# A change to a kernel

A Trainium2 kernel in raw Bass. Each change is traced through the code before it is run; then its result is given, and at the end why.

## The inputs

From the reference program:

~~~python
kernel_name = 'mk_xattn_ffn_d2_seqx_r4_fc6c06'
~~~

The reference program's inputs, by name, type and shape:

~~~text
x: float32 [128, 128, 256]
ctx_1024: float32 [128, 128, 256]
mask_1x1xSxS2_ik1: int32 [1, 1, 128, 128]
L0_xattn_w_q: float32 [256, 256]
L0_xattn_b_q: float32 [256]
L0_xattn_w_k: float32 [256, 256]
L0_xattn_b_k: float32 [256]
L0_xattn_w_v: float32 [256, 256]
L0_xattn_b_v: float32 [256]
L0_xattn_w_o: float32 [256, 256]
L0_xattn_b_o: float32 [256]
L0_ffn_Wg: float32 [256, 8]
L0_ffn_bg: float32 [8]
L0_ffn_W1: float32 [8, 256, 1024]
L0_ffn_b1: float32 [8, 1024]
L0_ffn_W2: float32 [8, 1024, 256]
L0_ffn_b2: float32 [8, 256]
L1_xattn_Wv: float32 [16, 16]
L1_xattn_Wk: float32 [16, 16]
L1_xattn_Wq: float32 [16, 16]
L1_xattn_Wo: float32 [256, 256]
L1_xattn_bo: float32 [256]
L1_ffn_W_fc: float32 [1024, 256]
L1_ffn_W_proj: float32 [256, 1024]
~~~

## The kernel

This version passes the check below. Parts that the changes do not touch are left out, as marked.

~~~python
from contextlib import ExitStack
import concourse.bass as bass
from concourse import mybir
F32 = mybir.dt.float32
F16 = mybir.dt.float16
BF16 = mybir.dt.bfloat16
I32 = mybir.dt.int32
U32 = mybir.dt.uint32
ALU = mybir.AluOpType
ACT = mybir.ActivationFunctionType
AX = mybir.AxisListType
P = 128
S = 128
D = 256
KB = D // P
HEADS = 16
DK = D // HEADS
PAIR = 2
QB = HEADS // 2
EXP = 8
HID = 1024
HB = HID // P
EPS = 1e-5
LN_X, CTX_X, W_X, QK_X, Y_X, H_X = 10, 6, 8, 6, 6, 6
# ... lines 25 to 40 stand in the diff
    def __init__(self, sem, per=1, count=None):
        self.sem, self.per, self.count = sem, per, count
    def wait(self, eng, unit, k=None):
        k = self.per if k is None else k
        v = unit.no * self.per + k
        if unit.static:
            if self.count is not None:
                v = min(v, self.count * self.per)
            if v <= 0:
                return
        eng.wait_ge(self.sem, v)
class DmaSig:
    def __init__(self, sems, n=1):
        self.sems, self.n = sems, n
    def inc(self, dma, unit):
        dma.then_inc(self.sems[unit.slot], 16)
    def wait(self, eng, unit):
        if unit.static and unit.no < 0:
            return
        eng.wait_ge(self.sems[unit.slot], (unit.turn + 1) * (16 * self.n))
# ... lines 61 to 80 stand in the diff
        for lag, task in tasks:
            if s - lag < count:
                task(Unit(0, s - lag))
# ... lines 84 to 103 stand in the diff
    def sb(self, name, shape, dt):
        return self.ctx.enter_context(self.nc.sbuf_tensor(f"{self.stage}_{name}", shape, dt))
    def ps(self, name):
        return self.ctx.enter_context(self.nc.psum_tensor(f"{self.stage}_{name}", [P, 512], F32))
    def sem(self, name):
        self.whole.sems.append(self.nc.alloc_semaphore(name=f"{self.stage}_{name}"))
        return self.whole.sems[-1]
# ... lines 111 to 113 left out
    def sig(self, name, per=1, count=None):
        return Sig(self.sem(name), per, count)
    def dsig(self, name, n=1):
        return DmaSig([self.sem(f"{name}_a"), self.sem(f"{name}_b")], n)
def three_passes(eng, out, l_hi, l_lo, r_hi, r_lo, start, stop):
    eng.matmul(out, l_hi, r_hi, start=start, stop=False)
    eng.matmul(out, l_hi, r_lo, start=False, stop=False)
    return eng.matmul(out, l_lo, r_hi, start=False, stop=stop)
def constants(nc, k, io):
    c = {}
    c["ident"] = k.sb("ident", [P, P], F32)
    c["identb"] = k.sb("identb", [P, P], BF16)
    c["sel"] = k.sb("sel", [P, HEADS, P], BF16)
    c["ones10"] = k.sb("ones10", [2, D], F16)
    c["ones6"] = k.sb("ones6", [2, D], F16)
    c["minus_half"] = k.sb("minus_half", [P, PAIR], F32)
    s = k.sem("s_const")
    with nc.Block() as block:
        @block.gpsimd
        def _(g):
# ... lines 134 to 141 left out
            for m in ("ident", "identb"):
                g.affine_select(out=c[m][:, :], in_=c[m][:, :], compare_op=ALU.not_equal, fill=1.0,
                                base=0, pattern=[[-1, P]], channel_multiplier=1).then_inc(s, 1)
# ... lines 145 to 153 left out
def prepare_weights(nc, k, c, mats, rows):
    out = {}
    jobs = []
    for name, w, tr in mats:
        n_out, n_in = (w.shape[0], w.shape[1]) if tr else (w.shape[1], w.shape[0])
        hi = k.sb(f"{name}_hi", [P, n_in // P, n_out], F16)
        lo = k.sb(f"{name}_lo", [P, n_in // P, n_out], F16)
# ... lines 161 to 163 left out
    with ExitStack() as tmp:
        kk = Kit(nc, tmp, f"{k.stage}_tmp", k.whole)
        bank = [kk.ps(f"prep_ps{i}") for i in range(2)]
# ... lines 167 to 191 left out
        with nc.Block() as block:
# ... lines 193 to 217 left out
            def _(act):
                act.wait_ge(s_ld, 16 * len(loads))
                for n, (kind, raw, ib, ob, nb, hi, lo, _l) in enumerate(ordered):
# ... lines 221 to 223 left out
                    else:
                        src = raw[:, ib, :]
                    act.activation(hi, src, ACT.Copy, scale=p2(W_X)).then_inc(s_hi, 1)
                for name, b in rows:
                    raw, parts, dst = rrow[name]
                    act.activation(parts[:, 0, :], raw[:, :], ACT.Copy, scale=p2(W_X)).then_inc(s_hi, 1)
            @block.vector
            def _(v):
                v.wait_ge(s_ld, 16 * len(loads))
                for n, (kind, raw, ib, ob, nb, hi, lo, _l) in enumerate(ordered):
                    v.wait_ge(s_hi, n + 1)
                    src = bank[n % 2][:, 0:nb * P] if kind == "t" else raw[:, ib, :]
                    v.scalar_tensor_tensor(out=lo, in0=src, scalar=p2(W_X), in1=hi, op0=ALU.mult,
                                           op1=ALU.subtract).then_inc(s_lo, 1)
                for n, (name, b) in enumerate(rows):
                    raw, parts, dst = rrow[name]
# ... lines 240 to 244 left out
class Norm:
# ... lines 246 to 251 left out
        self.xn = [k.sb(f"{name}_xn{i}", [P, PAIR, D], F32) for i in range(2)]
        self.s_st = k.sig(f"{name}_s_st", PAIR)
        self.s_mv = k.sig(f"{name}_s_mv", PAIR)
        self.s_ve = k.sig(f"{name}_s_ve")
# ... lines 256 to 266 left out
    def rstd(self, g, u):
        s = u.slot
        self.s_mv.wait(g, u)
        self.s_xn.wait(g, u.back(2))
        settle(g, self.ticks_g)
        g.tensor_scalar(self.ve[s][:, :], self.mv[s][:, :, 1], EPS, p2(-2 * LN_X), ALU.add,
                        ALU.mult).then_inc(self.s_ve.sem, 1)
        self.s_ve.wait(g, u)
        g.tensor_tensor(self.rs[s][:, :], self.ve[s][:, :], self.c["minus_half"][:, :],
                        ALU.pow).then_inc(self.s_rs.sem, 1)
    def apply(self, v, u, x):
        s = u.slot
        self.s_rs.wait(v, u)
        for a in range(PAIR):
            v.tensor_scalar(self.xn[s][:, a, :], x[:, a, :], self.mv[s][:, a, 0:1],
                            self.rs[s][:, a:a + 1], ALU.subtract, ALU.mult).then_inc(self.s_xn.sem, 1)
def transpose_pair(pe, bank, x, ident):
    for kb in range(KB):
        for a in range(PAIR):
# ... lines 286 to 291 stand in the diff
    units = n_seq // PAIR
    exp_scale = p2(-2 * QK_X) * (DK ** -0.5 if first else D ** -0.5)
    x_in, x_out, h_out = (io["x"], io["x1"], io["h"]) if first else (io["x2"], io["x3"], io["h3"])
    ctx = ExitStack()
# ... lines 296 to 310 stand in the diff
        mT = two("mT", [P, PAIR, S], BF16)
        pt = [k.sb(f"pt{i}", [P, CH, S], F32) for i in range(4)]
        yE = two("yE", [P, PAIR, 512], F32)
        rec = two("rec", [P, PAIR, HEADS], F32)
        yn = two("yn", [P, PAIR, D], F32)
        yT = two("yT", [P, 2, KB, PAIR * S], F16)
        x1 = two("x1", [P, PAIR, D], F32)
        hT = two("hT", [P, 2, KB, PAIR * S], F16)
# ... lines 319 to 321 left out
        qkd = [nc.dram_tensor(f"qk_scratch{int(first)}{i}", (4, D, PAIR * S), F16, kind="Internal").ap() for i in range(2)]
        ring = [k.ps(f"ring{i}") for i in range(3)]
        sb_ = [k.ps(f"score{i}") for i in range(2)]
# ... lines 325 to 353 stand in the diff
        with nc.Block() as block:
            @block.sync
            def _(sp):
                def load(u):
                    s = u.slot
                    ln0.s_xn.wait(sp, u.back(2))
                    d_x.inc(sp.dma_start(xin[s][:, :, :], xv[u.no]), u)
                    (s_tc if first else s_ve).wait(sp, u.back(2))
                    d_c.inc(sp.dma_start(cin[s][:, :, :], cv[u.no]), u)
                def store_x1(u):
                    s_x1.wait(sp, u)
                    d_x1.inc(sp.dma_start(x1v[u.no], x1[u.slot][:, :, :]), u)
                def store_h(u):
                    s_hl.wait(sp, u)
                    s_hh.wait(sp, u)
                    d_h.inc(sp.dma_start(h_out[u.no], hT[u.slot][:, :, :, :]), u)
                def reload_x(u):
                    s_x1.wait(sp, u.back(2))
                    d_xr.inc(sp.dma_start(xr[u.slot][:, :, :], xv[u.no]), u)
                def store_ct(u):
# ... lines 374 to 400 stand in the diff
                    d_h.wait(sp, last)
                    if first:
                        d_ct.wait(sp, last)
                if first:
                    sp.wait_ge(s_idx, 1)
                    sp.dma_start(idx_d, i8[0:n_seq, 0:2]).then_inc(s_idxd, 16)
# ... lines 407 to 417 stand in the diff
                    s_mx.wait(p, u)
                    s_mt.wait(p, u.back(2))
                    settle(p, ticks_g)
                    part = [m3[s][:, :, 16 * i:16 * i + 16] for i in range(PARTS)]
# ... lines 422 to 429 left out
                    then(p.tensor_tensor(nm[s][:, :, :], nm[s][:, :, :], part[0], ALU.subtract))
                    then(p.tensor_copy(part[1], nm[s][:, :, :]))
                    then(p.tensor_tensor(nm[s][:, :, :], nm[s][:, :, :], part[1], ALU.subtract))
                    then(p.tensor_copy(part[2], nm[s][:, :, :]))
# ... lines 434 to 461 stand in the diff
                            three_passes(pe, o, hi[:, kb, mb * P:(mb + 1) * P], lo[:, kb, mb * P:(mb + 1) * P],
                                         x[:, 0, kb, :], x[:, 1, kb, :], kb == 0, False)
                        m = pe.matmul(o, w[bias][:, mb * P:(mb + 1) * P], ones[:, :], start=False, stop=True)
# ... lines 465 to 471 stand in the diff
                        m = three_passes(pe, ring[2][:, kb * 256:(kb + 1) * 256], hi[:, 0, :], lo[:, 0, :],
                                         x[:, 0, kb, :], x[:, 1, kb, :], True, True)
# ... lines 474 to 480 stand in the diff
                        for kb in range(KB):
                            three_passes(pe, o, x[:, 0, kb, at], x[:, 1, kb, at], hi[:, kb, :], lo[:, kb, :],
                                         kb == 0, False)
                        m = pe.matmul(o, ones[:, 0:S], w[bias][:, :], start=False, stop=True)
# ... lines 485 to 500 stand in the diff
                    rows = slice(64 * hh, 64 * hh + 3 * DK)
# ... lines 502 to 513 stand in the diff
                                          skip_group_check=True)
                        m.then_inc(s_s.sem, 1)
# ... lines 516 to 523 stand in the diff
                def score_t(n):
                    a, ch = n // CHUNKS, n % CHUNKS
                    hh, g4 = ch // 2, ch % 2
                    rows = slice(64 * hh, 64 * hh + 3 * DK)
                    at = slice(a * S, (a + 1) * S)
                    def go(u):
                        s_e.wait(pe, u, n - 1)
                        s_mte.wait(pe, u)
# ... lines 532 to 538 stand in the diff
                                      skip_group_check=True)
                        for j in range(CH):
                            m = pe.matmul(o[:, j, :], c["sel"][rows, 8 * hh + 4 * g4 + j, :], mT[u.slot][rows, a, :],
                                          start=False, stop=j == CH - 1, skip_group_check=True)
                        m.then_inc(s_st.sem, 1)
                    return go
                def av(n):
                    a, ch = n // CHUNKS, n % CHUNKS
                    hh, g4 = ch // 2, ch % 2
                    def go(u):
                        s_e.wait(pe, u, n + 1)
                        if n == 0:
                            s_ve.wait(pe, u)
                        if ch == 0:
# ... lines 553 to 589 stand in the diff
                        at = slice(a * S, (a + 1) * S)
                        for kb in range(KB):
                            three_passes(pe, out, hT[u.slot][:, 0, kb, at], hT[u.slot][:, 1, kb, at], hi[:, kb, :],
# ... lines 593 to 640 stand in the diff
                        s_st.wait(act, u, n + 1)
                        s_av.wait(act, u, n - 3)
                        act.activation(pt[n % 4][:, :, :], tb[n % 2][:, :].rearrange("p (j n) -> p j n", j=CH),
                                       ACT.Exp, scale=exp_scale).then_inc(s_e.sem, 1)
                    return go
                def copy_y(a):
                    def go(u):
                        s_av.wait(act, u, CHUNKS * (a + 1))
                        s_yt.wait(act, u.back(2), a + 1)
                        act.activation(yE[u.slot][:, a, :], avb[:, :], ACT.Copy).then_inc(s_ye.sem, 1)
                    return go
                def copy_gate(u):
                    s_g.wait(act, u)
# ... lines 654 to 686 stand in the diff
                def norm0(u):
                    s_tx.wait(v, u.back(2))
                    ln0.apply(v, u, xin[u.slot])
                def add_x(u):
                    s_o.wait(v, u)
# ... lines 692 to 698 stand in the diff
                    s_x1.wait(v, u)
                    ln1.stats(v, u, x1[u.slot])
                def norm1(u):
                    s_t1.wait(v, u.back(2))
                    ln1.apply(v, u, x1[u.slot])
                def row_max(n):
                    a, ch = n // CHUNKS, n % CHUNKS
                    def go(u):
                        s_s.wait(v, u, n + 1)
                        if n == 0:
                            s_m3.wait(v, u.back(2))
                        v.tensor_reduce(mx[u.slot][:, a, CH * ch:CH * ch + CH],
                                        sb_[n % 2][:, :].rearrange("p (j n) -> p j n", j=CH), AX.X,
                                        ALU.max).then_inc(s_mx.sem, 1)
                    return go
                def norm_y(a):
# ... lines 715 to 722 stand in the diff
                        v.tensor_tensor(yn[u.slot][:, a, :].rearrange("p (b hh d) -> p hh b d", hh=2, d=DK),
                                        y[:, :, 0:DK].rearrange("p (hh b) d -> p hh b d", hh=2),
                                        r.to_broadcast([P, 2, QB, DK]), ALU.mult).then_inc(s_yn.sem, 1)
                    return go
                def top(u):
                    s_gl.wait(v, u)
                    s_gt.wait(v, u.back(2))
                    settle(v, ticks_v)
                    for a in range(PAIR):
                        v.max(g8[u.slot][:, a, :], gl[u.slot][:, a, :]).then_inc(s_g8.sem, 1)
                    s_g8.wait(v, u)
# ... lines 734 to 744 stand in the diff
        e = kk.sb("gate_e", [P, n_seq], F32)
        d = kk.sb("gate_d", [P, n_seq], F32)
        s = kk.sem("s_gate")
        with nc.Block() as block:
            @block.vector
            def _(v):
                v.tensor_tensor(d[:, :], top[:, :, 1], top[:, :, 0], ALU.subtract).then_inc(s, 1)
# ... lines 752 to 756 left out
                v.tensor_scalar(gate[:, :, 0], d[:, :], p2(-H_X - W_X), None, ALU.mult).then_inc(s, 1)
                v.wait_ge(s, 5)
                v.tensor_tensor(gate[:, :, 1], gate[:, :, 0], e[:, :], ALU.mult).then_inc(s, 1)
            @block.scalar
            def _(act):
                act.wait_ge(s, 1)
                act.activation(e[:, :], d[:, :], ACT.Exp).then_inc(s, 1)
def prepare_experts(nc, k, c, io, idx_d, n_seq):
# ... lines 765 to 772 left out
    with ExitStack() as tmp:
        kk = Kit(nc, tmp, f"{k.stage}_expert", k.whole)
        raw = [kk.sb(f"expert_raw{i}", [P, KB * HID], F32) for i in range(3)]
        b1r = kk.sb("b1_raw", [EXP * HB, P], F32)
        bank = kk.ps("b1_ps")
        s_ld = [kk.sem(f"expert_ld{i}") for i in range(3)]
        s_hi, s_lo, s_b, s_t, s_i = (kk.sem(f"expert_{x}") for x in ("hi", "lo", "b", "t", "i"))
        def view(i, name):
            return raw[i % 3][:, :].rearrange("p (b n) -> p b n", b=KB if name == "w1" else HB)
        with nc.Block() as block:
            @block.sync
            def _(sp):
# ... lines 785 to 792 left out
            def _(pe):
# ... lines 794 to 796 left out
            def _(act):
# ... lines 798 to 801 left out
            def _(v):
# ... lines 803 to 810 left out
def experts(nc, k0, c, w, io, n_seq, gate):
    units = n_seq // PAIR
    NC = PAIR * 2 * 2
    with ExitStack() as ctx:
        k = Kit(nc, ctx, f"{k0.stage}_loop", k0.whole)
        two = lambda name, shape, dt: [k.sb(f"{name}{i}", shape, dt) for i in range(2)]
        hT = two("moe_h", [P, 2, KB, PAIR * S], F16)
# ... lines 818 to 820 left out
        NH = 4
        hf = [k.sb(f"hf{i}", [P, 4, S], F32) for i in range(NH)]
        hh = [k.sb(f"hh{i}", [P, 4, S], F16) for i in range(NH)]
# ... lines 824 to 826 left out
        d_h, d_x, d_o = k.dsig("m_h"), k.dsig("m_x"), k.dsig("m_o")
# ... lines 828 to 957 left out
        kk = Kit(nc, tmp, f"{k.stage}_shared", k.whole)
        bd = [kk.sb(f"bd{i}", [P, P], F32) for i in range(3)]
        wo = kk.sb("wo_raw2", [P, KB, D], F32)
# ... lines 961 to 964 left out
        s_z, s_ld, s_mk, s_pe, s_v, s_a = (kk.sem(f"sh_{x}") for x in ("z", "ld", "mk", "pe", "v", "a"))
# ... lines 966 to 1013 left out
                v.scalar_tensor_tensor(out=w["wo"][1][:, :, :], in0=v4(b3[:, :]), scalar=p2(W_X),
                                       in1=w["wo"][0][:, :, :], op0=ALU.mult, op1=ALU.subtract)
# ... lines 1016 to 1018 left out
F_X = 4
def spiking(nc, k0, c, w, io, n_seq):
    units = n_seq // PAIR
    NC = HB // 2
# ... lines 1023 to 1025 left out
        two = lambda name, shape, dt: [k.sb(f"{name}{i}", shape, dt) for i in range(2)]
        hT = two("sp_h", [P, 2, KB, PAIR * S], F16)
# ... lines 1028 to 1037 left out
        d_h, d_x, d_o = k.dsig("p_h"), k.dsig("p_x"), k.dsig("p_o")
        s_m1, s_r, s_q, s_hi, s_lo, s_m2 = (k.sig(f"p_{n}", NC) for n in "m1 r q hi lo m2".split())
# ... lines 1040 to 1108 left out
                def copy_y(u):
                    s_m2.wait(act, u)
                    s_out.wait(act, u.back(2))
                    act.activation(y[u.slot][:, :, :], yb[u.slot][:, :].rearrange("p (a n) -> p a n", a=PAIR), ACT.Copy,
                                   scale=p2(-F_X - W_X)).then_inc(s_y.sem, 1)
# ... lines 1114 to 1165 left out
def build(nc, io, n_seq=128):
    with ExitStack() as ctx:
        k = Kit(nc, ctx, "all")
        c = constants(nc, k, io)
        for name in ("x1", "x2", "x3"):
            io[name] = nc.dram_tensor(f"{name}_scratch", (n_seq, S, D), F32, kind="Internal").ap()
        for name in ("h", "h3"):
            io[name] = nc.dram_tensor(f"{name}_scratch", (n_seq // PAIR, P, 2, KB, PAIR * S), F16, kind="Internal").ap()
        io["ct"] = nc.dram_tensor("ct_scratch", (n_seq // PAIR, 2, D, PAIR * S), F16, kind="Internal").ap()
        idx_d = nc.dram_tensor("idx_scratch", (n_seq, 2), U32, kind="Internal").ap()
        top = k.sb("top", [P, n_seq, 2], F32)
        gate = k.sb("gate", [P, n_seq, 2], F32)
# ... lines 1178 to 1204 left out
def kernel(**inputs):
# ... lines 1206 to 1209 left out
    arrays, io = {}, {}
    short = {"ctx_1024": "ctx", "mask_1x1xSxS2_ik1": "mask"}
    for name, value in inputs.items():
# ... lines 1213 to 1217 left out
        io[key] = nc.dram_tensor(f"in_{key}", a.shape, mybir.dt.from_np(a.dtype), kind="ExternalInput").ap()
    n_seq = io["x"].shape[0]
    io["out"] = nc.dram_tensor("out_x", tuple(io["x"].shape), F32, kind="ExternalOutput").ap()
# ... lines 1221 to 1223 left out
~~~

## The check

Each version is built for the chip and then run in the instruction-level simulator with its race detector on. The run must end, and the outputs must be finite and agree with the reference within bounds. A version can fail by a data race, a semaphore race, a deadlock, NaN or inf, wrong values, a read of memory that it has not written, or a refusal by the build. The simulator fills memory that was never written with NaN and refuses most reads of bytes that still belong to an earlier tile.

## Change 1, to the kernel above

~~~diff
--- before.py
+++ after.py
@@ -25,16 +25,16 @@
 PARTS = 3
 CHUNKS = 4
 CH = 4
+LOOP = 4
 def p2(e):
     return float(2.0 ** e)
 class Unit:
     def __init__(self, base, off):
         self.base, self.off = base, off
-        self.slot = off % 2
-        static = isinstance(base, int)
-        self.no = 2 * base + off if static else base * 2 + off
-        self.turn = base + off // 2
-        self.static = static
+        self.slot, self.slot4 = off % 2, off % 4
+        self.static = isinstance(base, int)
+        self.no = base * LOOP + off
+        self.turn = base * (LOOP // 2) + off // 2
     def back(self, lag):
         return Unit(self.base, self.off - lag)
 class Sig:
@@ -61,20 +61,20 @@
 def settle(eng, ticks):
     eng.sem_inc(ticks, 1)
 def run_steps(eng, tasks, count, depth):
-    peel = depth + 2 + depth % 2
+    peel = -(-(depth + 2) // LOOP) * LOOP
     if count <= peel:
         for s in range(count + depth):
             for lag, task in tasks:
                 if 0 <= s - lag < count:
                     task(Unit(0, s - lag))
         return
-    assert count % 2 == 0
+    assert count % LOOP == 0
     for s in range(peel):
         for lag, task in tasks:
             if s - lag >= 0:
                 task(Unit(0, s - lag))
-    with eng.Fori(peel // 2, count // 2) as i:
-        for k in range(2):
+    with eng.Fori(peel // LOOP, count // LOOP) as i:
+        for k in range(LOOP):
             for lag, task in tasks:
                 task(Unit(i, k - lag))
     for s in range(count, count + depth):
@@ -84,20 +84,17 @@
 class Bank:
     def __init__(self, users, count):
         self.users, self.count = users, count
-    def wait(self, eng, n, unit):
-        step_off = unit.off + self.users[n][0]
-        for d in range(1, 1 + 8 * len(self.users)):
-            m = n - d
-            lag, freed, k = self.users[m % len(self.users)]
-            if lag == 9999:
-                continue
-            before = Unit(unit.base, step_off + m // len(self.users) - lag)
+        self.at = {u[0]: i for i, u in enumerate(users)}
+    def wait(self, eng, name, unit):
+        n = self.at[name]
+        step = unit.off + self.users[n][1]
+        for m in range(n - 1, n - 1 - 8 * len(self.users), -1):
+            _, lag, freed, k = self.users[m % len(self.users)]
+            before = Unit(unit.base, step + m // len(self.users) - lag)
             if unit.static and not 0 <= before.off < self.count:
                 continue
             freed.wait(eng, before, k)
             return
-def split_dma(eng, dst, src):
-    return eng.dma_start(dst, src)
 class Kit:
     def __init__(self, nc, ctx, stage, whole=None):
         self.nc, self.ctx, self.stage, self.whole, self.sems = nc, ctx, stage, whole or self, []
@@ -286,6 +283,11 @@
             at = (kb * PAIR + a) * P
             m = pe.transpose(bank[:, at:at + P], x[:, a, kb * P:(kb + 1) * P], ident)
     return m
+T_FIRST = 5
+def lag_t(n):
+    return 4 if n < T_FIRST else 5
+def slot_of(buffers, u):
+    return buffers[u.slot if len(buffers) == 2 else u.slot4]
 def v4(t):
     return t.rearrange("p (b n) -> p b n", b=KB)
 def attention(nc, k0, c, w, io, n_seq, first, glog_top=None, idx_d=None):
@@ -296,15 +298,16 @@
     with ctx:
         k = Kit(nc, ctx, f"{k0.stage}_loop", k0.whole)
         two = lambda name, shape, dt: [k.sb(f"{name}{i}", shape, dt) for i in range(2)]
+        four = lambda name, shape, dt: [k.sb(f"{name}{i}", shape, dt) for i in range(4)]
         xin = two("xin", [P, PAIR, D], F32)
         cin = two("cin", [P, PAIR, D], F32)
         xr = two("xr", [P, PAIR, D], F32)
         xT = two("xT", [P, 2, KB, PAIR * S], F16)
-        cT = two("cT", [P, 2, KB, PAIR * S], F16)
+        cT = four("cT", [P, 2, KB, PAIR * S], F16)
         qk = two("qk", [P, 4, KB, PAIR * S], F16)
-        qS = two("qS", [P, QB, PAIR * S], F16)
-        kS = two("kS", [P, QB, PAIR * S], F16)
-        vx = two("vx", [P, PAIR, HEADS, 2 * DK], F32)
+        qS = four("qS", [P, QB, PAIR * S], F16)
+        kS = four("kS", [P, QB, PAIR * S], F16)
+        vx = four("vx", [P, PAIR, HEADS, 2 * DK], F32)
         mx = two("mx", [P, PAIR, HEADS], F32)
         nm = two("nm", [P, PAIR, HEADS], F32)
         m3 = two("m3", [P, PAIR, P], BF16)
@@ -325,29 +328,29 @@
         tb = [k.ps(f"scoreT{i}") for i in range(2)]
         avb = k.ps("av")
         tag = "a" if first else "b"
-        s_init, N0 = k.sem("s_init"), 8
+        s_init, N0 = k.sem("s_init"), 14
         ticks_v, ticks_g = k.sem("ticks_v"), k.sem("ticks_g")
         ln0, ln1 = (Norm(k, f"{n}{tag}", c, ticks_v, ticks_g) for n in ("ln0", "ln1"))
         d_x, d_c, d_xr = k.dsig("d_x"), k.dsig("d_c"), k.dsig("d_xr")
-        d_qk, d_st, d_x1, d_h = k.dsig("d_qk"), k.dsig("d_st", 12), k.dsig("d_x1"), k.dsig("d_h")
+        d_q, d_k, d_x1, d_h = k.dsig("d_q"), k.dsig("d_k"), k.dsig("d_x1"), k.dsig("d_h")
+        d_stq, d_stk = k.dsig("d_stq", 6), k.dsig("d_stk", 6)
         d_ct = k.dsig("d_ct")
         g = lambda name, per=1: k.sig(name, per)
         s_tx, s_tc, s_xh, s_xl, s_ch, s_cl = g("s_tx"), g("s_tc"), g("s_xh"), g("s_xl"), g("s_ch"), g("s_cl")
         s_q, s_k, s_v, s_qh, s_ql, s_kh, s_kl, s_ve = (g(n) for n in "s_q s_k s_v s_qh s_ql s_kh s_kl s_vev".split())
         NC = PAIR * CHUNKS
+        DEPTH = 7
         s_s, s_mx, s_st, s_e, s_av = (g(n, NC) for n in "s_s s_mx s_st s_e s_av".split())
         s_ye, s_yt, s_rec, s_yn = (g(n, PAIR) for n in "s_ye s_yt s_rec s_yn".split())
         s_m3, s_mt, s_mte = g("s_m3", 7), g("s_mt"), g("s_mte")
         s_y2, s_yh, s_yl, s_o, s_x1, s_t1, s_hh, s_hl = (g(n) for n in "s_y2 s_yh s_yl s_o s_x1 s_t1 s_hh s_hl".split())
         s_g, s_gl, s_g8, s_gt = g("s_g"), g("s_gl"), g("s_g8", PAIR), g("s_gt")
         s_idx, s_idxd = k.sem("s_idx"), k.sem("s_idxd")
-        if first:
-            bank0 = Bank([(1, s_xl, 1), (4, s_mte, 1), (2, s_kl, 1), (4, s_yn, 2)], units)
-            bank1 = Bank([(1, s_cl, 1), (6, s_gl, 1), (2, s_ve, 1), (5, s_hl, 1)], units)
-        else:
-            bank0 = Bank([(1, s_xl, 1), (4, s_mte, 1), (9999, s_kl, 1), (4, s_yn, 2)], units)
-            bank1 = Bank([(9999, s_cl, 1), (9999, s_gl, 1), (9999, s_ve, 1), (5, s_hl, 1)], units)
-        bank2 = Bank([(5, s_x1, 1), (2, s_ql, 1), (4, s_yn, 1), (4, s_yl, 1)], units)
+        only_first = lambda *users: list(users) if first else []
+        banks = [Bank([("y0", 5, s_yn, 1)] + only_first(("k", 2, s_kl, 1)) + [("y1", 5, s_yn, 2), ("t_y", 5, s_yl, 1)], units),
+                 Bank([("o", 6, s_x1, 1), ("t_max", 4, s_mte, 1), ("t_x", 1, s_xl, 1), ("t_1", 6, s_hl, 1)]
+                      + only_first(("gate", 6, s_gl, 1)), units),
+                 Bank([("q", 2, s_ql, 1)] + only_first(("t_c", 1, s_cl, 1), ("v", 2, s_ve, 1)), units)]
         xv = x_in.rearrange("(u a) s d -> u s a d", a=PAIR)
         cv = io["ctx"].rearrange("(u a) s d -> u s a d", a=PAIR)
         x1v = x_out.rearrange("(u a) s d -> u s a d", a=PAIR)
@@ -374,27 +377,44 @@
                     s_cl.wait(sp, u)
                     s_ch.wait(sp, u)
                     d_ct.inc(sp.dma_start(io["ct"][u.no].rearrange("w (b p) n -> p w b n", p=P),
-                                          cT[u.slot][:, :, :, :]), u)
-                def stacks(u):
-                    s = u.slot
+                                          cT[u.slot4][:, :, :, :]), u)
+                def store_q(u):
                     s_ql.wait(sp, u)
+                    d_stq.wait(sp, u.back(2))
+                    d_q.inc(sp.dma_start(scratch(u, 0), qk[u.slot][:, 0:2, :, :]), u)
+                def store_k(u):
+                    s_kl.wait(sp, u)
+                    d_stk.wait(sp, u.back(2))
+                    d_k.inc(sp.dma_start(scratch(u, 2), qk[u.slot][:, 2:4, :, :]), u)
+                def scratch(u, at):
+                    return qkd[u.slot][at:at + 2].rearrange("w (b p) n -> p w b n", p=P)
+                def stack(u, done, dst, parts):
+                    for hh in range(2):
+                        for i, part in enumerate(parts):
+                            src = part.rearrange("(b h d) n -> h d b n", h=2, d=DK)[hh]
+                            at = 64 * hh + DK * i
+                            done.inc(sp.dma_start(dst[u.slot4][at:at + DK, :, :], src), u)
+                def stack_q(u):
+                    d_q.wait(sp, u)
+                    s_st.wait(sp, u.back(4))
+                    hi, lo = qkd[u.slot][0], qkd[u.slot][1]
+                    stack(u, d_stq, qS, (hi, hi, lo))
+                def stack_k(u):
                     if first:
-                        s_kl.wait(sp, u)
-                    d_st.wait(sp, u.back(2))
-                    n = 4 if first else 2
-                    d_qk.inc(sp.dma_start(qkd[s][0:n].rearrange("w (b p) n -> p w b n", p=P), qk[s][:, 0:n, :, :]), u)
-                    d_qk.wait(sp, u)
-                    s_st.wait(sp, u.back(2))
-                    s_s.wait(sp, u.back(2))
-                    for dst, order in ((qS, (0, 0, 1)), (kS, (2, 3, 2))):
-                        for hh in range(2):
-                            for part, which in enumerate(order):
-                                src = qkd[s][which] if first or which < 2 else io["ct"][u.no][which - 2]
-                                src = src.rearrange("(b h d) n -> h d b n", h=2, d=DK)[hh]
-                                at = 64 * hh + DK * part
-                                d_st.inc(sp.dma_start(dst[s][at:at + DK, :, :], src), u)
-                tasks = [(0, load), (5, store_x1), (6, store_h), (4, reload_x)] + [(2, store_ct)] * first
-                run_steps(sp, tasks + [(2, stacks)], units, 6)
+                        d_k.wait(sp, u)
+                        hi, lo = qkd[u.slot][2], qkd[u.slot][3]
+                    else:
+                        hi, lo = io["ct"][u.no][0], io["ct"][u.no][1]
+                    s_st.wait(sp, u.back(4))
+                    stack(u, d_stk, kS, (hi, lo, hi))
+                if first:
+                    tasks = [(2, store_ct), (0, load), (6, store_x1), (2, store_q), (5, reload_x), (2, store_k),
+                             (2, stack_q), (2, stack_k), (6, store_h)]
+                else:
+                    tasks = [(2, stack_k), (0, load), (6, store_x1), (2, store_q), (5, reload_x), (2, stack_q),
+                             (6, store_h)]
+                sp.wait_ge(s_init, N0)
+                run_steps(sp, tasks, units, DEPTH)
                 for s in range(2):
                     last = Unit(0, units - 2 + s)
                     d_x1.wait(sp, last)
@@ -407,11 +427,12 @@
                     sp.wait_ge(s_idxd, 16)
             @block.gpsimd
             def _(p):
-                for s in range(2):
-                    p.memset(m3[s][:, :, :], 0.0).then_inc(s_init, 1)
-                    p.memset(vx[s][:, :, :, :], 1.0).then_inc(s_init, 1)
-                    p.memset(qS[s][:, :, :], 0.0).then_inc(s_init, 1)
-                    p.memset(kS[s][:, :, :], 0.0).then_inc(s_init, 1)
+                for t in m3:
+                    p.memset(t[:, :, :], 0.0).then_inc(s_init, 1)
+                for t in vx:
+                    p.memset(t[:, :, :, :], 1.0).then_inc(s_init, 1)
+                for t in qS + kS:
+                    p.memset(t[:, :, :], 0.0).then_inc(s_init, 1)
                 p.wait_ge(s_init, N0)
                 def maxima(u):
                     s = u.slot
@@ -434,28 +455,30 @@
                     p.tensor_copy(m3[s][:, :, 64:112], m3[s][:, :, 0:48]).then_inc(s_m3.sem, 1)
                 def ctx_as_v(u):
                     d_c.wait(p, u)
-                    s_av.wait(p, u.back(2))
+                    s_av.wait(p, u.back(4))
                     settle(p, ticks_g)
-                    p.tensor_copy(vx[u.slot][:, :, :, 0:DK],
+                    p.tensor_copy(vx[u.slot4][:, :, :, 0:DK],
                                   cin[u.slot][:, :, :].rearrange("p a (h d) -> p a h d", d=DK)).then_inc(s_ve.sem, 1)
-                tasks = [(5, lambda u: ln1.rstd(p, u)), (0, lambda u: ln0.rstd(p, u))]
-                tasks += [] if first else [(2, ctx_as_v)]
-                run_steps(p, tasks + [(3, maxima)], units, 6)
+                def rstd0(u):
+                    ln0.rstd(p, u)
+                def rstd1(u):
+                    ln1.rstd(p, u)
+                run_steps(p, [(4, maxima), (6, rstd1)] + ([] if first else [(2, ctx_as_v)]) + [(0, rstd0)], units, DEPTH)
             @block.tensor
             def _(pe):
                 pe.wait_ge(s_init, N0)
                 ident = c["ident"][:, :]
                 def t_x(u):
                     ln0.s_xn.wait(pe, u)
-                    bank0.wait(pe, 0, u)
-                    transpose_pair(pe, ring[0], ln0.xn[u.slot], ident).then_inc(s_tx.sem, 1)
+                    banks[1].wait(pe, "t_x", u)
+                    transpose_pair(pe, ring[1], ln0.xn[u.slot], ident).then_inc(s_tx.sem, 1)
                 def t_c(u):
                     d_c.wait(pe, u)
-                    bank1.wait(pe, 0, u)
-                    transpose_pair(pe, ring[1], cin[u.slot], ident).then_inc(s_tc.sem, 1)
+                    banks[2].wait(pe, "t_c", u)
+                    transpose_pair(pe, ring[2], cin[u.slot], ident).then_inc(s_tc.sem, 1)
                 def project(u, bank, src, name, bias, ones):
                     hi, lo = w[name]
-                    x = src[u.slot]
+                    x = src(u)
                     for mb in range(KB):
                         o = bank[:, mb * 256:(mb + 1) * 256]
                         for kb in range(KB):
@@ -465,7 +488,7 @@
                     return m
                 def fold_q(u):
                     s_xl.wait(pe, u)
-                    bank2.wait(pe, 1, u)
+                    banks[2].wait(pe, "q", u)
                     hi, lo = w["wa"]
                     x = xT[u.slot]
                     for kb in range(KB):
@@ -474,7 +497,7 @@
                     m.then_inc(s_q.sem, 1)
                 def project_rows(u, bank, src, name, bias, ones):
                     hi, lo = w[name]
-                    x = src[u.slot]
+                    x = src(u)
                     for a in range(PAIR):
                         o = bank[:, a * D:(a + 1) * D]
                         at = slice(a * S, (a + 1) * S)
@@ -485,16 +508,16 @@
                     return m
                 def q(u):
                     s_xl.wait(pe, u)
-                    bank2.wait(pe, 1, u)
-                    project(u, ring[2], xT, "wq", "bq", c["ones10"]).then_inc(s_q.sem, 1)
+                    banks[2].wait(pe, "q", u)
+                    project(u, ring[2], lambda u: xT[u.slot], "wq", "bq", c["ones10"]).then_inc(s_q.sem, 1)
                 def kk(u):
                     s_cl.wait(pe, u)
-                    bank0.wait(pe, 2, u)
-                    project(u, ring[0], cT, "wk", "bk", c["ones6"]).then_inc(s_k.sem, 1)
+                    banks[0].wait(pe, "k", u)
+                    project(u, ring[0], lambda u: cT[u.slot4], "wk", "bk", c["ones6"]).then_inc(s_k.sem, 1)
                 def vv(u):
                     s_cl.wait(pe, u)
-                    bank1.wait(pe, 2, u)
-                    project_rows(u, ring[1], cT, "wv", "bv", c["ones6"]).then_inc(s_v.sem, 1)
+                    banks[2].wait(pe, "v", u)
+                    project_rows(u, ring[2], lambda u: cT[u.slot4], "wv", "bv", c["ones6"]).then_inc(s_v.sem, 1)
                 def score(n):
                     a, ch = n // CHUNKS, n % CHUNKS
                     hh, g4 = ch // 2, ch % 2
@@ -502,12 +525,13 @@
                     at = slice(a * S, (a + 1) * S)
                     def go(u):
                         if n == 0:
-                            d_st.wait(pe, u)
+                            d_stq.wait(pe, u)
+                            d_stk.wait(pe, u)
                         s_mx.wait(pe, u, n - 1)
                         for j in range(CH):
                             b = 4 * g4 + j
-                            m = pe.matmul(sb_[n % 2][:, j * S:(j + 1) * S], qS[u.slot][rows, b, at],
-                                          kS[u.slot][rows, b, at], start=first or j == 0, stop=first,
+                            m = pe.matmul(sb_[n % 2][:, j * S:(j + 1) * S], qS[u.slot4][rows, b, at],
+                                          kS[u.slot4][rows, b, at], start=first or j == 0, stop=first,
                                           skip_group_check=not first)
                         if not first:
                             m = pe.matmul(sb_[n % 2][:, :], c["identb"][:, :], w["mask"][:, :], start=False, stop=True,
@@ -516,8 +540,8 @@
                     return go
                 def t_max(u):
                     s_m3.wait(pe, u)
-                    bank0.wait(pe, 1, u)
-                    o = ring[0][:, 0:S].bitcast(BF16)
+                    banks[1].wait(pe, "t_max", u)
+                    o = ring[1][:, 0:S].bitcast(BF16)
                     for a in range(PAIR):
                         m = pe.transpose(o[:, a * S:(a + 1) * S], m3[u.slot][:, a, :], c["identb"][:, :])
                     m.then_inc(s_mt.sem, 1)
@@ -532,7 +556,7 @@
                         o = tb[n % 2][:, :].rearrange("p (j n) -> p j n", j=CH)
                         for j in range(CH):
                             b = 4 * g4 + j
-                            pe.matmul(o[:, j, :], kS[u.slot][rows, b, at], qS[u.slot][rows, b, at], start=j == 0,
+                            pe.matmul(o[:, j, :], kS[u.slot4][rows, b, at], qS[u.slot4][rows, b, at], start=j == 0,
                                       stop=False, skip_group_check=True)
                         if not first:
                             pe.matmul(tb[n % 2][:, :], c["identb"][:, :], w["maskT"][:, :], start=False, stop=False,
@@ -553,37 +577,34 @@
                             s_ye.wait(pe, u, a)
                         for j in range(CH):
                             head = 2 * (4 * g4 + j) + hh
-                            m = pe.matmul(avb[32 * j:32 * j + 32, ch * S:(ch + 1) * S], vx[u.slot][:, a, head, :],
+                            m = pe.matmul(avb[32 * j:32 * j + 32, ch * S:(ch + 1) * S], vx[u.slot4][:, a, head, :],
                                           pt[n % 4][:, j, :], start=True, stop=True)
                         m.then_inc(s_av.sem, 1)
                     return go
                 def y_rows(a):
                     def go(u):
                         s_ye.wait(pe, u, a + 1)
-                        if a == 0:
-                            bank2.wait(pe, 2, u)
-                        else:
-                            bank0.wait(pe, 3, u)
+                        banks[0].wait(pe, f"y{a}", u)
                         for ch in range(CHUNKS):
                             at = slice(ch * P, (ch + 1) * P)
-                            m = pe.transpose(ring[2 if a == 0 else 0][:, at], yE[u.slot][:, a, at], ident)
+                            m = pe.transpose(ring[0][:, at], yE[u.slot][:, a, at], ident)
                         m.then_inc(s_yt.sem, 1)
                     return go
                 def t_y(u):
                     s_yn.wait(pe, u)
-                    bank2.wait(pe, 3, u)
-                    transpose_pair(pe, ring[2], yn[u.slot], ident).then_inc(s_y2.sem, 1)
+                    banks[0].wait(pe, "t_y", u)
+                    transpose_pair(pe, ring[0], yn[u.slot], ident).then_inc(s_y2.sem, 1)
                 def o(u):
                     s_yl.wait(pe, u)
-                    bank2.wait(pe, 0, u)
-                    project_rows(u, ring[2], yT, "wo", "bo", c["ones6"]).then_inc(s_o.sem, 1)
+                    banks[1].wait(pe, "o", u)
+                    project_rows(u, ring[1], lambda u: yT[u.slot], "wo", "bo", c["ones6"]).then_inc(s_o.sem, 1)
                 def t_1(u):
                     ln1.s_xn.wait(pe, u)
-                    bank1.wait(pe, 3, u)
+                    banks[1].wait(pe, "t_1", u)
                     transpose_pair(pe, ring[1], ln1.xn[u.slot], ident).then_inc(s_t1.sem, 1)
                 def gate(u):
                     s_hl.wait(pe, u)
-                    bank1.wait(pe, 1, u)
+                    banks[1].wait(pe, "gate", u)
                     hi, lo = w["wg"]
                     for a in range(PAIR):
                         out = ring[1][:, a * EXP:(a + 1) * EXP]
@@ -593,48 +614,50 @@
                                          lo[:, kb, :], kb == 0, False)
                         m = pe.matmul(out, c["ones10"][:, 0:S], w["bg"][:, :], start=False, stop=True)
                     m.then_inc(s_g.sem, 1)
-                tasks = [(1, t_x)] + [(1, t_c)] * first + [(5, o), (4, t_max), (4, score_t(0))] + [(6, gate)] * first
-                for n in range(1, NC):
-                    tasks += [(4, score_t(n)), (4, av(n - 1))]
-                tasks += [(2, q if first else fold_q), (4, av(NC - 1)), (3, score(0)), (3, score(1))]
-                tasks += [(2, kk)] * first + [(3, score(2)), (3, score(3))] + [(2, vv)] * first
-                tasks += [(3, score(4)), (4, y_rows(0)), (3, score(5)), (4, y_rows(1)), (3, score(6)),
-                          (3, score(7)), (5, t_1), (4, t_y)]
-                run_steps(pe, tasks, units, 6)
+                items = [[(6, o)], [(5, y_rows(0)), (2, q if first else fold_q)], [(4, t_max)] + [(2, kk)] * first,
+                         [(1, t_x)] + [(1, t_c)] * first, [(5, y_rows(1)), (6, t_1)], [(2, vv)] * first,
+                         [(5, t_y)], [(6, gate)] * first]
+                tasks = []
+                for part in range(NC):
+                    n = (part + T_FIRST) % NC
+                    tasks += [(lag_t(n), score_t(n))] + items[part]
+                    n = (n - 1) % NC
+                    tasks += [(4 if n < T_FIRST - 1 else 5, av(n)), (3, score(part))]
+                run_steps(pe, tasks, units, DEPTH)
             @block.scalar
             def _(act):
                 act.wait_ge(s_init, N0)
                 def hi_part(done, src, dst, after, freed, scale):
                     def go(u):
                         after.wait(act, u)
-                        for f in freed:
-                            f.wait(act, u.back(2))
-                        act.activation(dst[u.slot][:, 0, :, :], v4(src), ACT.Copy, scale=scale).then_inc(done.sem, 1)
-                    return go
-                hi_x = hi_part(s_xh, ring[0][:, :], xT, s_tx, [s_q], 1.0)
-                hi_c = hi_part(s_ch, ring[1][:, :], cT, s_tc, [s_v, d_ct], p2(CTX_X))
-                hi_y = hi_part(s_yh, ring[2][:, :], yT, s_y2, [s_o], p2(Y_X))
-                hi_h = hi_part(s_hh, ring[1][:, :], hT, s_t1, [s_g] * first + [d_h], 1.0)
+                        for f, ago in freed:
+                            f.wait(act, u.back(ago))
+                        act.activation(slot_of(dst, u)[:, 0, :, :], v4(src), ACT.Copy, scale=scale).then_inc(done.sem, 1)
+                    return go
+                hi_x = hi_part(s_xh, ring[1][:, :], xT, s_tx, [(s_q, 2)], 1.0)
+                hi_c = hi_part(s_ch, ring[2][:, :], cT, s_tc, [(s_v, 4), (d_ct, 4)], p2(CTX_X))
+                hi_y = hi_part(s_yh, ring[0][:, :], yT, s_y2, [(s_o, 2)], p2(Y_X))
+                hi_h = hi_part(s_hh, ring[1][:, :], hT, s_t1, [(s_g, 2)] * first + [(d_h, 2)], 1.0)
                 def hi_q(u):
                     s_q.wait(act, u)
-                    d_qk.wait(act, u.back(2))
+                    d_q.wait(act, u.back(2))
                     act.activation(qk[u.slot][:, 0, :, :], v4(ring[2][:, :]), ACT.Copy,
                                    scale=p2(QK_X - LN_X - W_X)).then_inc(s_qh.sem, 1)
                 def hi_k(u):
                     s_k.wait(act, u)
-                    d_qk.wait(act, u.back(2))
+                    d_k.wait(act, u.back(2))
                     act.activation(qk[u.slot][:, 2, :, :], v4(ring[0][:, :]), ACT.Copy,
                                    scale=p2(QK_X - CTX_X - W_X)).then_inc(s_kh.sem, 1)
                 def copy_v(u):
                     s_v.wait(act, u)
-                    s_av.wait(act, u.back(2))
-                    act.activation(vx[u.slot][:, :, :, 0:DK],
-                                   ring[1][:, :].rearrange("p (a h d) -> p a h d", a=PAIR, d=DK), ACT.Copy,
+                    s_av.wait(act, u.back(4))
+                    act.activation(vx[u.slot4][:, :, :, 0:DK],
+                                   ring[2][:, :].rearrange("p (a h d) -> p a h d", a=PAIR, d=DK), ACT.Copy,
                                    scale=p2(-CTX_X - W_X)).then_inc(s_ve.sem, 1)
                 def copy_max(u):
                     s_mt.wait(act, u)
                     s_st.wait(act, u.back(2))
-                    act.activation(mT[u.slot][:, :, :], ring[0][:, 0:S].bitcast(BF16).rearrange("p (a n) -> p a n", a=PAIR),
+                    act.activation(mT[u.slot][:, :, :], ring[1][:, 0:S].bitcast(BF16).rearrange("p (a n) -> p a n", a=PAIR),
                                    ACT.Copy).then_inc(s_mte.sem, 1)
                 def expo(n):
                     def go(u):
@@ -654,33 +677,34 @@
                     s_g8.wait(act, u.back(2))
                     act.activation(gl[u.slot][:, :, :], ring[1][:, 0:PAIR * EXP].rearrange("p (a n) -> p a n", a=PAIR),
                                    ACT.Copy, scale=p2(-LN_X - W_X)).then_inc(s_gl.sem, 1)
-                tasks = [(1, hi_x)] + [(1, hi_c)] * first + [(4, copy_max)]
-                for n in range(NC):
-                    tasks.append((4, expo(n)))
-                    if n == 1 and first:
-                        tasks.append((6, copy_gate))
-                    if n == CHUNKS:
-                        tasks.append((4, copy_y(0)))
-                tasks += [(2, hi_q), (4, copy_y(1))] + [(2, hi_k), (2, copy_v)] * first + [(5, hi_h), (4, hi_y)]
-                run_steps(act, tasks, units, 6)
+                items = [[], [], [(2, hi_q), (4, copy_max)], [(2, hi_k)] * first, [(1, hi_x), (5, copy_y(1))],
+                         [(6, hi_h)], [(2, copy_v)] * first, [(5, hi_y)]]
+                tasks = []
+                for part in range(NC):
+                    n = (part + T_FIRST) % NC
+                    tasks += items[part] + [(lag_t(n), expo(n))]
+                    if part == 4:
+                        tasks += [(1, hi_c)] * first
+                tasks += [(4, copy_y(0))] + [(6, copy_gate)] * first
+                run_steps(act, tasks, units, DEPTH)
             @block.vector
             def _(v):
                 v.wait_ge(s_init, N0)
                 def lo_part(done, src, dst, w0, after, freed, scale):
                     def go(u):
                         after.wait(v, u)
-                        for f in freed:
-                            f.wait(v, u.back(2))
-                        v.scalar_tensor_tensor(out=dst[u.slot][:, w0 + 1, :, :], in0=v4(src), scalar=scale,
-                                               in1=dst[u.slot][:, w0, :, :], op0=ALU.mult,
+                        for f, ago in freed:
+                            f.wait(v, u.back(ago))
+                        v.scalar_tensor_tensor(out=slot_of(dst, u)[:, w0 + 1, :, :], in0=v4(src), scalar=scale,
+                                               in1=slot_of(dst, u)[:, w0, :, :], op0=ALU.mult,
                                                op1=ALU.subtract).then_inc(done.sem, 1)
                     return go
-                lo_x = lo_part(s_xl, ring[0][:, :], xT, 0, s_xh, [s_q], 1.0)
-                lo_c = lo_part(s_cl, ring[1][:, :], cT, 0, s_ch, [s_v, d_ct], p2(CTX_X))
-                lo_q = lo_part(s_ql, ring[2][:, :], qk, 0, s_qh, [d_qk], p2(QK_X - LN_X - W_X))
-                lo_k = lo_part(s_kl, ring[0][:, :], qk, 2, s_kh, [d_qk], p2(QK_X - CTX_X - W_X))
-                lo_y = lo_part(s_yl, ring[2][:, :], yT, 0, s_yh, [s_o], p2(Y_X))
-                lo_h = lo_part(s_hl, ring[1][:, :], hT, 0, s_hh, [s_g] * first + [d_h], 1.0)
+                lo_x = lo_part(s_xl, ring[1][:, :], xT, 0, s_xh, [(s_q, 2)], 1.0)
+                lo_c = lo_part(s_cl, ring[2][:, :], cT, 0, s_ch, [(s_v, 4), (d_ct, 4)], p2(CTX_X))
+                lo_q = lo_part(s_ql, ring[2][:, :], qk, 0, s_qh, [(d_q, 2)], p2(QK_X - LN_X - W_X))
+                lo_k = lo_part(s_kl, ring[0][:, :], qk, 2, s_kh, [(d_k, 2)], p2(QK_X - CTX_X - W_X))
+                lo_y = lo_part(s_yl, ring[0][:, :], yT, 0, s_yh, [(s_o, 2)], p2(Y_X))
+                lo_h = lo_part(s_hl, ring[1][:, :], hT, 0, s_hh, [(s_g, 2)] * first + [(d_h, 2)], 1.0)
                 def norm0_stats(u):
                     d_x.wait(v, u)
                     ln0.stats(v, u, xin[u.slot])
@@ -692,7 +716,7 @@
                     d_xr.wait(v, u)
                     d_x1.wait(v, u.back(2))
                     v.scalar_tensor_tensor(out=x1[u.slot][:, :, :],
-                                           in0=ring[2][:, :].rearrange("p (a n) -> p a n", a=PAIR),
+                                           in0=ring[1][:, :].rearrange("p (a n) -> p a n", a=PAIR),
                                            scalar=p2(-Y_X - W_X), in1=xr[u.slot][:, :, :], op0=ALU.mult,
                                            op1=ALU.add).then_inc(s_x1.sem, 1)
                 def norm1_stats(u):
@@ -715,8 +739,7 @@
                     def go(u):
                         s_yt.wait(v, u, a + 1)
                         s_y2.wait(v, u.back(2))
-                        bank = ring[2 if a == 0 else 0]
-                        y = bank[:, :].rearrange("p (h n) -> p h n", n=2 * DK)
+                        y = ring[0][:, :].rearrange("p (h n) -> p h n", n=2 * DK)
                         v.reciprocal(rec[u.slot][:, a, :], y[:, :, DK]).then_inc(s_rec.sem, 1)
                         s_rec.wait(v, u, a + 1)
                         r = rec[u.slot][:, a, :].rearrange("p (hh b) -> p hh b", hh=2).unsqueeze(3)
@@ -734,11 +757,14 @@
                     if u.static and u.no == 0:
                         v.max_index(i8[:, :], g8[0][:, 0, :], gl[0][:, 0, :]).then_inc(s_idx, 1)
                     v.tensor_copy(glog_top[:, bass.ts(u.no, PAIR), :], g8[u.slot][:, :, 0:2]).then_inc(s_gt.sem, 1)
-                tasks = [(1, lo_x)] + [(1, lo_c)] * first + [(5, add_x), (5, norm1_stats), (0, norm0_stats)]
-                tasks += [(6, top)] * first + [(5, norm1), (0, norm0), (2, lo_q), (3, row_max(0)), (3, row_max(1))]
-                tasks += [(2, lo_k)] * first + [(3, row_max(2)), (3, row_max(3)), (3, row_max(4)), (4, norm_y(0)), (3, row_max(5)),
-                         (4, norm_y(1)), (3, row_max(6)), (3, row_max(7)), (5, lo_h), (4, lo_y)]
-                run_steps(v, tasks, units, 6)
+                items = [([], [(6, add_x), (6, norm1_stats)]), ([], [(5, norm_y(0))]), ([], [(2, lo_q)]),
+                         ([(2, lo_k)] * first, [(6, norm1)]), ([(1, lo_x)], [(1, lo_c)] * first),
+                         ([(5, norm_y(1))], [(6, lo_h)]), ([], [(0, norm0_stats)]),
+                         ([(5, lo_y)], [(0, norm0)] + [(6, top)] * first)]
+                tasks = []
+                for part in range(NC):
+                    tasks += items[part][0] + [(3, row_max(part))] + items[part][1]
+                run_steps(v, tasks, units, DEPTH)
 def gates(nc, k, top, gate, n_seq):
     with ExitStack() as tmp:
         kk = Kit(nc, tmp, f"{k.stage}_tmp", k.whole)
~~~

### Trace

1. Hunks in order.
- `LOOP = 4`; `Unit` gains `slot4`; `no = base*4+off`, `turn = base*2+off//2`.
- `run_steps`: peel rounded to a multiple of 4, loop body of 4 steps.
- `Bank`: users looked up by name; `split_dma` removed.
- `T_FIRST = 5`, `lag_t`, `slot_of` added.
- `cT`, `qS`, `kS`, `vx` go to four buffers.
- `N0` 8 to 14; `d_qk`/`d_st` split into `d_q`, `d_k`, `d_stq`, `d_stk` (6 each); `DEPTH = 7`; new `banks` over `ring[0..2]`.
- SP: `stacks` split into `store_q`, `store_k`, `stack_q`, `stack_k`; new lags; wait on `s_init`.
- GpSimd: memsets, `ctx_as_v` on `slot4`, new order.
- PE, ACT, DVE: ring banks moved, `slot4` indices, (signal, ago) waits, new task orders.

2. Counts. units = 64; peel = ceil(9/4)*4 = 12; `Fori(3, 16)`; 64 % 4 = 0. Unit(3, -6): no 6, slot 0, slot4 2, turn 6-3 = 3 = 6//2. Experts and spiking share `run_steps`. Memsets: 2+4+8 = 14 = `N0`. `stack` issues 2x3 = 6 DMAs, matching `dsig(..., 6)`. `d_ct` at back(4) uses turn no//2 on the same-parity semaphore: the value is right. Added SBUF: 2x2 KiB (`cT`) + 4x4 KiB (`qS`, `kS`) + 2x4 KiB (`vx`) = 28 KiB per partition; the total cannot be formed from the printed lines.

3. Engine orders per step s (lag in brackets), chunk n = 5,6,7,0,1,2,3,4 over parts 0 to 7.
PE: p0 st5(5) o(6) av4(5) sc0; p1 st6 y0(5) q(2) av5 sc1; p2 st7 t_max(4) k(2) av6 sc2; p3 st0(4) t_x t_c av7(5) sc3; p4 st1 y1(5) t_1(6) av0(4) sc4; p5 st2 v av1 sc5; p6 st3 t_y av2 sc6; p7 st4 gate av3 sc7.
ACT: e5, e6, hi_q, copy_max, e7, hi_k, e0, hi_x, copy_y1(5), e1, hi_c, hi_h, e2, copy_v, e3, hi_y, e4, copy_y0(4), copy_gate.

4. Bank lists against PE order. ring0: y0, k, y1, t_y, as issued. ring1: o, t_max, t_x, t_1, gate, as issued. ring2: q, t_c, v, as issued. Each user waits for the last reader of the previous one: o waits on `s_gl` of unit s-7, `copy_gate` of the previous step; q waits on `s_ve` of s-3. In the second attention ring2 has q only, waiting `s_ql` of the unit before. At step 1, t_x skips o and t_max (negative units) and walks on to negative units only, so no wait is emitted.

5. Can PE and ACT block each other?
- y0(s-5) waits `s_ye` k=1: `copy_y(0)` at the end of ACT step s-1, which needs av3 in PE p7 of step s-1. Met.
- av4(5) has ch 0, a 1, and waits `s_ye` k=1: the same increment.
- av0(s-4) waits `s_ye` k=0, that is `copy_y(1)` of s-5. ACT issues it after hi_x (needs t_x, p3) and needs av7 (p3). Both precede p4.
- y1 at p4 waits the same copy and `s_kl` (lo_k, DVE part 3, after hi_k after k at p2).
- st0 at p3 waits `s_mte` (copy_max after t_max p2) and `s_e` n-1 = e6 of the previous unit. Met.
- e0 waits `s_av` k=-3, av4 of the previous unit at p0. e1 waits av5, e2 av6, e3 av7, e4 av0 at p4, e5 av1, e6 av2, e7 av3: all earlier on PE.
- t_c waits `s_ql`: lo_q at DVE part 2 after row_max2, needing sc2 at p2. Met.
- `s_e`, `s_st`, `s_av`, `s_ye` increment in unit-and-chunk order on their single engines.

6. DVE and GpSimd. GpSimd order: maxima(4), rstd1(6), ctx_as_v, rstd0(0). maxima(s-4) needs row_max7 from step s-1. rstd1 needs norm1_stats (DVE part 0, after add_x after o). norm1 at part 3 comes before t_1 at p4, and DVE part 3 needs only sc3. norm_y0 at part 1 needs y0 at p1; k at p2 waits for it. norm_y1 at part 5 feeds t_y at p6; sc5 precedes. lo_h at part 5 needs hi_h, after hi_c (t_c, p3) and e1 (st1, p4). lo_y at part 7 needs hi_y after t_y; sc7 waits only row_max5. top needs copy_gate after gate p7 and av3. `s_yn`: norm_y0 then norm_y1 of one unit, in order. Does maxima at lag 4 clash with `mx`? row_max0(u) waits `s_m3` of u-2, so the slot is guarded.

7. SP order, first attention: store_ct(s-2) needs lo_c from step s-1. load(s) waits norm0(s-2) and t_c(s-2). store_x1(s-6) needs add_x(s-6), which needs reload_x(s-6), issued in step s-1; that reload waits add_x(s-8), step s-2. reload_x(s-5) waits add_x(s-7). stack_q waits `s_st` of s-6, finished at st7 in step s-1. store_h(s-6) needs lo_h of step s. norm0_stats(s) at DVE part 6 needs load(s), issued early. add_x waits `d_x1` back(2), hi_h waits `d_h` back(2), both issued two steps earlier. No cycle appears.

8. Removed wait `s_s.wait(sp, u.back(2))`. `stack_q`/`stack_k` overwrite `qS`/`kS` slot4 of u-4 after `s_st.wait(sp, u.back(4))`. Scores of u-4 precede st7 of u-4 on PE, and st0 waited `s_mte`, which follows `s_m3`, `s_mx`, `s_s` at full count. The chain of semaphores closes it. `qkd` reuse: `d_stq.wait(sp, u.back(2))` and `d_stk.wait(...)` precede the stores. `qk` reuse: `d_q`, `d_k` back(2) on ACT and DVE.

9. Shared DMA semaphores. The Trainium skill, "DMA: Bandwidth & Descriptors", warns that two in-flight DMAs on one semaphore can meet a wait early. First attention: stack_q(u) follows store_q(u), which waited `d_stq` of u-2; stack_k(u) follows store_k(u), which waited `d_stk` of u-2. Second attention: `store_k` is not in the task list, and `stack_k` waits only `s_st.wait(sp, u.back(4))`. The old `d_st.wait(sp, u.back(2))` ran in both attentions; `d_stk` back(2) now runs only in `store_k`.

10. Is stack_k(u) otherwise ordered after PE's `d_stk.wait(pe, u-2)` at sc0 of step u+1? stack_k(u) opens SP step u+2. Waits SP has passed by then: step u+1 holds store_x1 (add_x, after o at p0, before sc0), store_q (lo_q(u-1), q at p1 of step u+1, after sc0), store_h (lo_h, t_1 at p4 of step u+1). q(u-1) follows sc0(u-2) on PE, so `s_ql.wait(sp, u-1)` lies after PE's wait at value 96*(turn+1). For u = 2: sc0(0) is in PE step 3 p0, q(1) in step 3 p1, and stack_k(2) in SP step 4 after store_q(1). The increments of turn+1 are ordered after that wait passed, through `s_q`, `s_qh`, `s_ql`.

11. `cT` and `d_ct`. hi_c(u) waits `s_v`, `d_ct` of u-4; k(u-4) precedes v(u-4) on PE. But `d_ct` has two semaphores by parity. store_ct(u) increments `d_ct[u%2]` after waiting only `s_cl`/`s_ch` of u, which imply `d_ct` of u-4, not u-2. So store_ct(0) and store_ct(2) share semaphore a, and nothing makes store_ct(2) follow completion of store_ct(0): no wait on `d_ct` precedes it. ACT's wait in hi_c(4) is `d_ct_a >= 16`. hi_c(4) runs in ACT step 5; store_ct(2) is issued at the start of SP step 4. Increments from both DMAs can make up the 16. Before the change back(2) placed hi_c(2)'s wait for 16 ahead of store_ct(2). Other DMA completions give no order, since completion is not FIFO per issuing engine by the same page. The value 16 is therefore reachable by mixed increments, and hi_c(4) may overwrite `cT[0]` unguarded.

12. `vx`: copy_v and ctx_as_v wait `s_av` back(4), an engine counter. In the second attention load(u) waits `s_ve` of u-2, done in GpSimd step u, ahead of rstd0(u). Bank1 and bank2 readers match their new writers.

13. Weighing. No deadlock and no count mismatch were found; space is unformed. The fault is `(d_ct, 4)` on a two-semaphore `DmaSig`: the wait for 16 in hi_c(4) can be met by store_ct(0) or store_ct(2), on every schedule, early in the first attention. The resulting write to `cT` is a secondary data race. The forecast is a semaphore race.

Verdict before the run: it fails with a semaphore race (chance of passing: 17 in 100).

### Result

The version passed the check.

## Why change 1 passed

A near version failed with a data race:

~~~text
RaceCondition: Single-core race (core 0)
WRITE(phase3_loop_kS0) without proper synchronization with prior op WRITE(phase3_loop_kS0) which is Pool instruction #752, but this WRITE is only synchronized with Pool instructions through #741. The current op is SDMA packets on HWDGE queue of SP (qSPDynamicHW) engines 0,1,2,3,4,5,6,7,8,9,10,11,12,13,14,15 (#1547 on engine 0).
Prior Instruction I-28070 :  PL Memset out=[dt.float16@phase3_loop_kS0_set:[[2048, 128], [1, 2048]]] mode=Const constant=0  update:S[phase3_loop_s_init]++1
[cut]
~~~

From that version to this one:

~~~diff
--- before.py
+++ after.py
@@ -378,5 +378,5 @@
                     s_ch.wait(sp, u)
                     d_ct.inc(sp.dma_start(io["ct"][u.no].rearrange("w (b p) n -> p w b n", p=P),
-                                          cT[u.slot][:, :, :, :]), u)
+                                          cT[u.slot4][:, :, :, :]), u)
                 def store_q(u):
                     s_ql.wait(sp, u)
@@ -414,4 +414,5 @@
                     tasks = [(2, stack_k), (0, load), (6, store_x1), (2, store_q), (5, reload_x), (2, stack_q),
                              (6, store_h)]
+                sp.wait_ge(s_init, N0)
                 run_steps(sp, tasks, units, DEPTH)
                 for s in range(2):
~~~

The weakest place is the first write into `kS` in the second attention, likely the `phase3` of the message. Its SP task list opens with `(2, stack_k)`. With `first` false, `stack_k(0)` has one wait, `s_st.wait(sp, u.back(4))`, which emits nothing for unit -4. The waits of `load(0)` and `load(1)` vanish the same way. Only `sp.wait_ge(s_init, N0)` then puts the DMA into `kS[0]` after `p.memset(t[:, :, :], 0.0)`.

The near version lacks that line; the diff's other line concerns `cT` in the first attention, not `kS`. The message names this pair: SP's DMA writing `phase3_loop_kS0` against the Pool memset #752, synchronized only through #741. The gap of 11 fits the code, as `kS[0]` is memset number 2+4+4+1 = 11.

Elsewhere the order came indirectly. In the first attention `stack_k` follows `s_kl.wait(sp, u)` and `d_k.wait(sp, u)`. Before the change, `stacks` began with `s_ql.wait(sp, u)`. `s_kl` and `s_ql` come from VectorE, which had passed `v.wait_ge(s_init, N0)`.

The rule comes from the message and the code: two writes to the same bytes from different engines need a semaphore chain. `N0` = 2+4+8 = 14 covers every memset. The pass is a simulator result; a chip run is not run.

The trace in hindsight. Step 11 went wrong: "Other DMA completions give no order, since completion is not FIFO per issuing engine". The Trainium skill, "DMA: Bandwidth & Descriptors", gives that caveat for a later DMA on fewer engines. It also states that each engine's semaphore write lands after all earlier writes of that engine. SP step 2 issues `store_ct(0)`, then `store_q(0)`, then passes `d_q.wait(sp, u)` in `stack_q`. Both stores span 128 partitions, which by that page means 16 engines. All 16 increments of `store_ct(0)` therefore land before `store_ct(2)` is issued in step 4, and the wait for 16 in `hi_c(4)` has one source. This is likely why the detector accepted `(d_ct, 4)`, which stands in the passing version. The engine count was never checked.

No step tested `sp.wait_ge(s_init, N0)`: step 1 listed it and step 2 only counted 14. The other counts recount correctly; those of experts and spiking cannot be made, as their depths are not printed. Step 6 says DVE part 3 "needs only sc3", although in the first attention `lo_k` there also waits for `hi_k`, as step 5 says; the order still holds.

To carry over. Before calling two DMAs on one semaphore ambiguous, check whether the issuing engine waits, between them, for full completion of a later DMA of its own queue, with the first and the later DMA both on all 16 engines. When a task list is reordered, check what the first trip's DMA still waits on once waits on negative units drop out, above all against initial memsets.
